# A change to a kernel

A Trainium2 kernel in raw Bass. Each change is traced through the code before it is run; then its result is given, and at the end why.

## The kernel

This version passes the check below. Parts that the changes do not touch are left out, as marked.

~~~python
from contextlib import ExitStack
import concourse.bass as bass
from concourse import mybir
ALU = mybir.AluOpType
ACT = mybir.ActivationFunctionType
F32 = mybir.dt.float32
BF16 = mybir.dt.bfloat16
FP8 = mybir.dt.float8e4
AX_X = mybir.AxisListType.X
P = 128
EPS = 1e-5
MAGIC = 1.5 * 2.0 ** 23
class Signal:
    def __init__(self, sem, per_batch, unit=1, credit=0):
        self.sem, self.per_batch, self.unit, self.credit = sem, per_batch, unit, credit
    def value(self, n, k):
        return n * (self.per_batch * self.unit) + (k + self.credit) * self.unit
def after(eng, signal, n, k=None):
    v = signal.value(n, signal.per_batch if k is None else k)
    if not isinstance(v, int) or v > 0:
        eng.wait_ge(signal.sem, v)
def decoder_layer(nc, x, ctx, wq, bq, wk, bk, wv, bv, wo, bo, w_gate, w_up, w_down, hadamard, identity, out):
    B, L, D = x.shape
    T, DK = ctx.shape[1:]
    F = w_gate.shape[0]
    DC, FC = D // P, F // P
    LT, TT = L // P, T // P
    HD = 16
    NH, NG = D // HD, DK // HD
    GQ = NH // NG
    LIN_SCALE = float(32) ** -0.5
    SLOT = 1024
    KR = 6 * HD
    KM = KR + 2
# ... lines 35 to 37 left out
    with ExitStack() as stack:
# ... lines 39 to 44 left out
        psum = stack.enter_context(nc.psum_tensor("psum", [P, 4, SLOT], F32))
# ... lines 46 to 50 left out
        wT = {m: sb(f"wT_{m}", [P, DC, D]) for m in "qkvo"}
# ... lines 52 to 67 left out
        xT, lin, elin, phik, phiq = (chunks(i) for i in range(5))
# ... lines 69 to 80 left out
        vpad = sb("vpad", [P, TT, NG, 32])
        kst = sb("kst", [P, NG, T], BF16)
        attn_mem = sb("attn_mem", [P, 8192])
        qst = attn_mem[:, 0:4096].bitcast(BF16).rearrange("p (h l) -> p h l", h=NH)
        prob = attn_mem[:, 4096:8192].rearrange("p (g t s) -> p g t s", g=2, t=TT)
        mneg = sb("mneg", [P, LT, NH])
# ... lines 87 to 104 left out
        dT = ffn_mem[:, 6144:8192].rearrange("p (c t) -> p c t", c=FC)
        hb1 = ffn_mem[:, 4096:5120].rearrange("p (l c t) -> p l c t", l=LT, c=DC)
        hb2 = ffn_mem[:, 5120:6144].rearrange("p (l c t) -> p l c t", l=LT, c=DC)
        hT = ffn_mem[:, 6144:7168].rearrange("p (c l) -> p c l", c=DC)
        hx = ffn_mem[:, 7168:8192].rearrange("p (l d) -> p l d", l=LT)
# ... lines 110 to 112 left out
        qxT = qd[:, 1024:2048].rearrange("p (c l) -> p c l", c=DC)
        qdT = sb("qdT", [P, FC, P], BF16)
        r3 = sb("r3", [P, LT, D])
        ones = r3[:, 0, 0:P]
        q_dram = nc.dram_tensor("q_dram", (3, D, L), BF16, kind="Internal").ap()
# ... lines 118 to 120 left out
        tern = [qd[:, :], qdT[:, :, :].rearrange("p c t -> p (c t)")]
        def after_apart(eng, sig, n, k=None):
            if isinstance(n, int):
                after(eng, sig, n, k)
            else:
# ... lines 126 to 146 stand in the diff
        def region(u):
            return psum[:, place[u][0], :]
        def fill_begins(pe, u, n, wait=after):
            slot = place[u][0]
            if slot in owner:
                _, batch, v = owner[slot]
                wait(pe, reader[v][0], batch, reader[v][1])
            owner[slot] = (chain[u], n, u)
        def fill_ends(mm, u):
            mm.then_inc(filled[chain[u], place[u][0]].sem, 1)
        def unit_filled(eng, u, n):
            slot, k = place[u]
            after(eng, filled[chain[u], slot], n, k + 1)
# ... lines 160 to 162 left out
        setup_reader = ["dve" if kind == "sum" or i % 2 else "act" for i, (kind, _, _) in enumerate(SETUP)]
# ... lines 164 to 174 left out
        xbo_made = signal("xbo_made", LT)
        v_made = signal("v_made", 1)
        k_parts = signal("k_parts", 4)
        kst_made = signal("kst_made", 1)
        xT_made = signal("xT_made", 1)
# ... lines 180 to 185 left out
        linT_made = signal("linT_made", 1)
# ... lines 187 to 195 left out
        neg_max = signal("neg_max", 16)
# ... lines 197 to 199 left out
        exp_made = signal("exp_made", 2 * NG)
        OT_made = signal("OT_made", NG)
# ... lines 202 to 212 left out
        qxT_made = signal("qxT_made", 1)
# ... lines 214 to 220 left out
        qd_made = signal("qd_made", 2)
# ... lines 222 to 224 left out
        y3_made = signal("y3_made", 2)
        stored = [signal(f"stored{t}", 1, 16) for t in range(LT)]
        reader.update({"kst": (kst_made, 1), "xT": (xT_made, 1), "K": (lin_made, DC), "Q": (lin_made, 2 * DC),
                       "V": (kv_made, DC), "O": (ln1, 1), "y1T": (qres_made, 1), "mT": (m1_made, 1),
                       "hT": (hT_made, 1), "hx": (hx_made, 1), "qxT": (qxT_made, 1)})
        reader.update({f"max{u}": (neg_max, u + 1) for u in range(16)})
        reader.update({f"s{u}": (exp_made, u + 1) for u in range(2 * NG)})
        reader.update({f"pv{g}": (OT_made, g + 1) for g in range(NG)})
        reader.update({f"ot{t}": (norm_step, 2 * t + 2) for t in range(LT)})
        reader.update({f"gate{j}": (sil_made, j + 1) for j in range(4)})
        reader.update({f"up{j}": (d_made, j + 1) for j in range(4)})
        reader.update({f"dT{t}{'ab'[k]}": (dT_made, 2 * t + k + 1) for t in range(LT) for k in range(2)})
        reader.update({f"H{t}{'ab'[k]}": (hd_made, 2 * t + k + 1) for t in range(LT) for k in range(2)})
        reader.update({f"qdT{t}": (qdT_made, t + 1) for t in range(LT)})
# ... lines 239 to 254 stand in the diff
            body(w, None, 0, None)
            body(w, 0, 1, None)
# ... lines 257 to 265 left out
        class Steps:
# ... lines 267 to 273 stand in the diff
                sp.dma_start(raw_sq[m], w.rearrange("(t p) d -> p t d", p=P)).then_inc(raw_in[m], 16)
                if m == 0:
                    sp.dma_start(ident[:, :], identity).then_inc(consts_in, 16)
                    sp.dma_start(had[:, :], hadamard).then_inc(consts_in, 16)
                    for j, b in enumerate((bq, bk, bv)):
                        sp.dma_start(bias[:, j, :], b.rearrange("(c p) -> p c", p=P),
                                     allow_slow_non_contiguous=True).then_inc(consts_in, 16)
                    sp.dma_start(bo_all[:, :], bo.rearrange("(o d) -> o d", o=1).broadcast_to([P, D])).then_inc(consts_in, 16)
            def load_ff(m):
# ... lines 283 to 290 stand in the diff
            load_ff(1)
# ... lines 292 to 310 stand in the diff
                        if part == 0:
                            after(sp, q_stacked, n - 1)
                        sp.dma_start(q_dram[part].rearrange("(c p) l -> p c l", p=P), qp[part])\
                            .then_inc(q_out[part].sem, 16)
                def s_mT(self, n):
                    after(sp, m0_made, n)
                    sp.dma_start(qst[KR:KR + 1, :, :], mp[:, 0, :]).then_inc(m_stacked.sem, 16)
# ... lines 318 to 324 stand in the diff
                after(sp, stored[t], B - 1)
        @block.tensor
        def _(pe):
            mm, tr = nc.tensor.matmul, nc.tensor.transpose
            pe.wait_ge(consts_in, 16 * 6)
            pe.wait_ge(consts_set, CONSTS)
            for i, (kind, m, k) in enumerate(SETUP):
# ... lines 332 to 334 left out
                slot = psum[:, i % 4, :]
                if kind == "square":
                    pe.wait_ge(raw_in[m], 16)
                    for dc in range(DC):
                        for e in range(2):
                            last = tr(slot[:, (2 * dc + e) * P:(2 * dc + e + 1) * P],
                                      raw_sq[m][:, 2 * k + e, dc * P:(dc + 1) * P], ident[:, :])
                elif kind == "sum":
                    pe.wait_ge(sums_step, 2 * (m + 1))
                    last = mm(slot[:, 0:1], ones, abtot[:, m:m + 1], start=True, stop=True)
                else:
                    pe.wait_ge(tern_made, 4 * m + k + 1)
                    o = slot.bitcast(BF16).rearrange("p (a b t) -> p a b t", a=4, b=4)
                    src = tern[(4 * m + k) % 2].rearrange("p (b a t) -> p a b t", a=4, b=4)
                    for a in range(4):
                        for b in range(4):
                            last = tr(o[:, a, b, :], src[:, a, b, :], ident16[:, :])
                last.then_inc(setup_filled, 1)
# ... lines 353 to 366 stand in the diff
                    o = region("kst").bitcast(BF16).rearrange("p (g t) -> p g t", g=NG)
                    for g in range(NG):
                        for t in range(TT):
                            last = tr(o[0:KM, g, t * P:(t + 1) * P], kst_in[:, t, g, 0:KM], ident16[:, :])
                    fill_ends(last, "kst")
                def x_load(self, n):
                    fill_begins(pe, "xT", n)
                    after(pe, x_loaded, n)
                    o = region("xT").rearrange("p (c l) -> p c l", c=DC)
                    for c in range(DC):
# ... lines 377 to 397 stand in the diff
                    o = region("y1T").rearrange("p (c l) -> p c l", c=DC)
                    for c in range(DC):
# ... lines 400 to 416 stand in the diff
                    for t in range(LT):
                        last = tr(region("mT")[0:NH, t * P:(t + 1) * P], mneg[:, t, :], ident[:, :])
                    fill_ends(last, "mT")
# ... lines 420 to 425 stand in the diff
                            last = mm(region(u)[32 * h:32 * h + 32, 0:L], vpad[:, t, g, :],
                                      prob[:, g % 2, t, h * L:(h + 1) * L], start=t == 0, stop=t == TT - 1,
                                      skip_group_check=True)
                    fill_ends(last, u)
                def s_scores(self, n, g):
                    if g == 0:
                        after(pe, m_stacked, n)
                    for t in range(TT):
                        u = f"s{2 * g + t}"
                        fill_begins(pe, u, n)
                        for h in range(0, GQ, 2):
                            last = mm(region(u)[:, h * L:(h + 2) * L], kst[0:KM, g, t * P:(t + 1) * P],
                                      qst[0:KM, GQ * g + h:GQ * g + h + 2, :], start=True, stop=True)
                        fill_ends(last, u)
                    if g:
                        self.weighted(n, g - 1)
                def s_out(self, n):
                    self.weighted(n, NG - 1)
                    after(pe, OT_made, n)
                    for t in range(LT):
                        fill_begins(pe, f"ot{t}", n)
# ... lines 447 to 453 stand in the diff
                    for c in range(DC):
# ... lines 455 to 461 stand in the diff
                        for c in range(DC):
# ... lines 463 to 469 stand in the diff
                    for c in range(DC):
                        for t in range(LT):
                            last = tr(o[:, c, t * P:(t + 1) * P], qx[:, t, c * P:(c + 1) * P], ident16[:, :])
                    fill_ends(last, "qxT")
# ... lines 474 to 480 stand in the diff
                            f0 = half * HALF + k * 512
                            for c in range(DC):
                                last = mm(region(u)[:, k * 512:(k + 1) * 512], qxT[:, c, t * P:(t + 1) * P],
                                          w[:, c, f0:f0 + 512], start=c == 0, stop=c == DC - 1)
                        fill_ends(last, u)
                def c_dT(self, n, t):
                    after(pe, fly[t], n)
                    for k in range(2):
                        u = f"dT{t}{'ab'[k]}"
                        fill_begins(pe, u, n)
                        for c in range(8):
                            last = tr(region(u)[:, c * P:(c + 1) * P], act_d[:, t, 8 * k + c, :], ident[:, :])
                        fill_ends(last, u)
                def c_H(self, n, t):
                    for k in range(2):
                        u = f"H{t}{'ab'[k]}"
                        fill_begins(pe, u, n)
                        after(pe, dT_made, n, 2 * t + k + 1)
                        for c in range(8):
                            last = mm(region(u)[:, c * P:(c + 1) * P], dT[:, 8 * k + c, :], had[:, :],
                                      start=True, stop=True)
                        fill_ends(last, u)
                def c_q(self, n, t):
                    u = f"qdT{t}"
                    fill_begins(pe, u, n)
                    after(pe, qd_made, n, t + 1)
                    for c in range(FC):
                        last = tr(region(u).bitcast(BF16)[:, c * P:(c + 1) * P], qd[:, c * P:(c + 1) * P], ident16[:, :])
                    fill_ends(last, u)
                def c_dn(self, n, t):
                    u = f"dn{t}"
                    fill_begins(pe, u, n, after_apart)
                    after_apart(pe, qdT_made, n, t + 1)
                    for c in range(FC):
# ... lines 515 to 521 stand in the diff
        def setup_copies(eng, who, copy, copy8):
            for i, (kind, m, k) in enumerate(SETUP):
# ... lines 524 to 526 left out
                slot = psum[:, i % 4, :]
                if kind == "square":
                    dst = wT["qkvo"[m]][:, :, 2 * k * P:(2 * k + 2) * P]
                    copy(dst, slot.rearrange("p (c e) -> p c e", c=DC)).then_inc(setup_read[who], 1)
                else:
                    src = slot.bitcast(BF16).rearrange("p (a f) -> p a f", a=4)
# ... lines 533 to 535 left out
        def _(act):
# ... lines 537 to 543 left out
            class Scalar(Steps):
                def s_begin(self, n):
                    unit_filled(act, "kst", n)
                    copy(kst[0:KM, :, :], region("kst").bitcast(BF16)[0:KM, :].rearrange("p (g t) -> p g t", g=NG))\
                        .then_inc(kst_made.sem, 1)
                def x_load(self, n):
                    unit_filled(act, "xT", n)
                    copy(work[:, 0, :], region("xT")).then_inc(xT_made.sem, 1)
                def linear(self, n, u, j, which):
                    unit_filled(act, u, n)
                    if which:
                        after(act, phi_made, n, 1)
                    for c in range(DC):
                        nc.scalar.activation(lin[:, c, :], region(u)[:, c * L:(c + 1) * L], ACT.Identity,
# ... lines 558 to 567 stand in the diff
                    after(act, qres_made, n)
                    copy(qp[1], qres).then_inc(q1_made.sem, 1)
                def s_mT(self, n):
                    unit_filled(act, "mT", n)
                    copy(mp[:, 0, :], region("mT")[0:NH, 0:L]).then_inc(m0_made.sem, 1)
                def s_scores(self, n, g):
                    if g >= 2:
                        unit_filled(act, f"pv{g - 2}", n)
                    for t in range(TT):
# ... lines 577 to 589 stand in the diff
                                             scale=sc[:, 3, t:t + 1]).then_inc(hx_round.sem, 1)
                    unit_filled(act, "qxT", n)
                    copy(qxT, region("qxT").bitcast(BF16)[:, 0:1024].rearrange("p (c l) -> p c l", c=DC))\
                        .then_inc(qxT_made.sem, 1)
                def c_gu(self, n, j):
                    if j == 0:
                        after(act, xscale, n)
                    unit_filled(act, f"gate{j}", n)
                    nc.scalar.activation(sil[:, j % 2, :], region(f"gate{j}"), ACT.Silu,
                                         scale=sc[:, 4, j // 2:j // 2 + 1]).then_inc(sil_made.sem, 1)
                def c_dT(self, n, t):
                    for k in range(2):
                        u = f"dT{t}{'ab'[k]}"
                        unit_filled(act, u, n)
                        copy(dT[:, 8 * k:8 * k + 8, :], region(u).rearrange("p (c t) -> p c t", c=8))\
                            .then_inc(dT_made.sem, 1)
                def c_H(self, n, t):
# ... lines 607 to 617 left out
                def c_q(self, n, t):
                    u = f"qdT{t}"
                    unit_filled(act, u, n)
                    copy(qdT[:, :, :].rearrange("p c t -> p (c t)"), region(u).bitcast(BF16)).then_inc(qdT_made.sem, 1)
            all_batches(act, Scalar())
        def butterfly(eng, ops, n, t, s):
            if s == 0:
                after(eng, d_made, n, 2 * t + 2)
            else:
                after(eng, fly[t], n, 2 * s)
            other = (act_e, act_f[:, :, :])[t]
            src, dst = (act_d[:, t, :, :], other) if s % 2 == 0 else (other, act_d[:, t, :, :])
            src, dst = (v.rearrange("p (a two b) t -> p a two (b t)", a=2 ** s, two=2) for v in (src, dst))
            for j, op in enumerate((ALU.add, ALU.subtract)):
                ops.tensor_tensor(dst[:, :, j, :], src[:, :, 0, :], src[:, :, 1, :], op).then_inc(fly[t].sem, 1)
        @block.vector
        def _(dve):
# ... lines 635 to 637 left out
            nc.vector.memset(kst_in[:, :, :, KR:], 1.0).then_inc(consts_set, 1)
# ... lines 639 to 655 left out
            def absolute_sums(m):
# ... lines 657 to 660 left out
                nc.vector.tensor_reduce(abtot[:, m:m + 1], absum[:, :], AX_X, ALU.add).then_inc(sums_step, 1)
            def read_setup(i):
# ... lines 663 to 666 left out
                slot = psum[:, i % 4, :]
                if kind == "square":
                    nc.vector.tensor_copy(wT["qkvo"[m]][:, :, 2 * k * P:(2 * k + 2) * P],
                                          slot.rearrange("p (c e) -> p c e", c=DC)).then_inc(setup_read["dve"], 1)
# ... lines 671 to 692 left out
            def statistics(n, signal_, first, r, st, m_v, ve, tiles):
# ... lines 694 to 696 left out
                for t in tiles:
                    k += 1
                    after_apart(dve, signal_, n, k)
# ... lines 700 to 704 left out
            class Vector(Steps):
                def phi(self, n, which, dst):
                    after(dve, elin_made, n, which + 1)
                    nc.vector.tensor_scalar(work[:, 2, :], work[:, 2, :], 1.0, None, ALU.min).then_inc(emin_made.sem, 1)
# ... lines 709 to 719 stand in the diff
                        nc.vector.scalar_tensor_tensor(out=phik[:, c, :], in0=region("V")[:, c * L:(c + 1) * L],
                                                       scalar=bias[:, 2, c:c + 1], in1=phik[:, c, :],
                                                       op0=ALU.add, op1=ALU.mult).then_inc(kv_made.sem, 1)
                    for c in range(DC):
                        after(dve, kv_made, n, c + 1)
                        nc.vector.tensor_tensor_scan(elin[:, c, :], phik[:, c, :], phik[:, c, :], 0.0,
                                                     ALU.add, ALU.bypass).then_inc(kvsum_made.sem, 1)
                    after(dve, kvsum_made, n)
# ... lines 728 to 734 stand in the diff
                    nc.vector.tensor_tensor(yf, region("O"), yf, ALU.add).then_inc(ln1.sem, 1)
                    after(dve, ln1, n, 1)
                    statistics(n, ln1, 1, y1, stats, mv, vare, (0, 1))
                    after(dve, rstd1, n)
                    for t in range(LT):
                        nc.vector.tensor_scalar(y1[:, t, :], y1[:, t, :], mv[:, t, 0:1], rstd[:, t:t + 1],
                                                ALU.subtract, ALU.mult).then_inc(ln1.sem, 1)
                def x_split(self, n):
                    after(dve, q0_made, n)
                    after(dve, ln1, n)
                    nc.vector.tensor_tensor(qres, region("y1T").rearrange("p (c l) -> p c l", c=DC), qp[0],
# ... lines 746 to 758 stand in the diff
                        .then_inc(m1_made.sem, 1)
                def take_weighted(self, n, g):
                    unit_filled(dve, f"pv{g}", n)
                    nc.vector.tensor_copy(OT[:, g, :], region(f"pv{g}")[:, 0:L]).then_inc(OT_made.sem, 1)
                def s_scores(self, n, g):
                    if g:
                        self.take_weighted(n, g - 1)
                def s_out(self, n):
                    self.take_weighted(n, NG - 1)
                    for t in range(LT):
                        unit_filled(dve, f"ot{t}", n)
# ... lines 770 to 774 left out
                                                rd.rearrange("p (h o) -> p h o", o=1).broadcast_to([P, NH, HD]), ALU.mult)\
                            .then_inc(norm_step.sem, 1)
# ... lines 777 to 783 stand in the diff
                    for t in range(LT):
                        nc.vector.tensor_scalar(y2[:, t, :], r2[:, t, :], fmv[:, t, 0:1], frstd[:, t:t + 1],
                                                ALU.subtract, ALU.mult).then_inc(y2_made.sem, 1)
                def scales(self, n, sig, k, s, src, size, dequant):
                    root = float(size) ** -0.5
                    nc.vector.tensor_reduce(s[0], src, AX_X, ALU.max, apply_absolute_value=True).then_inc(sig.sem, 1)
# ... lines 790 to 794 left out
                    nc.vector.tensor_scalar(s[3], s[2], 127.0 * root, None, ALU.mult).then_inc(sig.sem, 1)
# ... lines 796 to 802 stand in the diff
                    t, half = divmod(j, 2)
                    unit_filled(dve, f"up{j}", n)
                    after(dve, sil_made, n, j + 1)
# ... lines 806 to 816 stand in the diff
                                act_e.rearrange("p c t -> p (c t)"), F, (2,))
# ... lines 818 to 820 left out
                    nc.vector.tensor_scalar(qd[:, :], act_e.rearrange("p c t -> p (c t)"), MAGIC, 127.0,
                                            ALU.subtract, ALU.min).then_inc(qd_made.sem, 1)
                def c_dn(self, n, t):
                    unit_filled(dve, f"dn{t}", n)
                    after(dve, stored[t], n - 1)
                    nc.vector.scalar_tensor_tensor(out=r3[:, t, :], in0=region(f"dn{t}")[:, 0:D], scalar=ds[:, 4, t:t + 1],
# ... lines 827 to 830 left out
                    nc.vector.tensor_scalar(r3[:, t, :], r3[:, t, :], gmv[:, t, 0:1], grstd[:, t:t + 1],
                                            ALU.subtract, ALU.mult).then_inc(y3_made.sem, 1)
            all_batches(dve, Vector())
        @block.gpsimd
        def _(pool):
# ... lines 836 to 850 left out
                nc.gpsimd.tensor_tensor(dst, src, neg_half[:, 0:dst.shape[1]], ALU.pow).then_inc(sig.sem, 1)
# ... lines 852 to 858 stand in the diff
                    k = kst_in[:, :, :, :].rearrange("p t g r -> p (t g) r")
                    copy(k[:, :, 0:48].rearrange("p m (b d) -> p m b d", b=3), c.broadcast_to([P, TT * NG, 3, HD])).then_inc(k_parts.sem, 1)
                    after(pool, k_parts, n, 1)
                    nc.gpsimd.tensor_tensor(kres[:, :, :], c[:, :, 0, :], k[:, :, 0:16], ALU.subtract)\
                        .then_inc(k_parts.sem, 1)
                    after_apart(pool, k_parts, n, 2)
                    copy(k[:, :, 48:80].rearrange("p m (b d) -> p m b d", b=2),
                         kres[:, :, :].rearrange("p m (o d) -> p m o d", o=1)
                         .broadcast_to([P, TT * NG, 2, HD])).then_inc(k_parts.sem, 1)
                    after(pool, k_parts, n, 3)
                    nc.gpsimd.tensor_tensor(k[:, :, 80:96], kres[:, :, :], k[:, :, 48:64], ALU.subtract)\
                        .then_inc(k_parts.sem, 1)
                    after(pool, x_loaded, n)
                    after(pool, q0_made, n - 1)
# ... lines 873 to 892 stand in the diff
                        nc.gpsimd.tensor_tensor(hb1[:, :, 2 * j:2 * j + 2, :], y[:, :, 0:2, :], y[:, :, 2:4, :], op)\
                            .then_inc(had4.sem, 1)
                    after(pool, had4, n, 2)
                    a, b = (v.rearrange("p l (a two) t -> p (l a) two t", two=2) for v in (hb1, hb2))
# ... lines 897 to 903 stand in the diff
            all_batches(pool, Pool())
# ... lines 905 to 926 left out
~~~

## The check

Each version is built for the chip and then run in the instruction-level simulator with its race detector on. The run must end, and the outputs must be finite and agree with the reference within bounds. A version can fail by a data race, a semaphore race, a deadlock, NaN or inf, wrong values, a read of memory that it has not written, or a refusal by the build. The simulator fills memory that was never written with NaN and refuses most reads of bytes that still belong to an earlier tile.

## Change 1, to the kernel above

~~~diff
--- before.py
+++ after.py
@@ -126,21 +126,37 @@
                 v = eng.to_reg(sig.value(n, sig.per_batch if k is None else k))
                 eng.wait_ge(consts_set, CONSTS)
                 eng.wait_ge(sig.sem, v)
+        order = ["s_begin", "s_copy", "x_fetch"]
+        order += [("s_max", 0), ("s_max", 1)]
+        for j in range(4):
+            order += [("c_gu", j), ("s_max", 3 * j + 2), ("s_max", 3 * j + 3), ("s_max", 3 * j + 4)]
+        order += ["x_load", "x_prep", ("s_max", 14), ("s_max", 15), ("x_k", 0), ("x_k", 1), "s_mT", ("x_k", 2), ("x_k", 3),
+                  ("c_fly", 0), ("s_scores", 0), ("x_q", 0), ("x_q", 1), ("s_scores", 1), ("c_fly", 1), ("x_q", 2), ("x_q", 3),
+                  ("s_scores", 2), ("c_fly", 2), ("x_v", 0), ("x_v", 1), ("s_scores", 3), ("c_fly", 3), ("x_v", 2), ("x_v", 3),
+                  ("c_dT", 0), ("s_scores", 4), ("c_H", 0), ("s_scores", 5), ("x_o", 0), ("x_o", 1), ("c_dT", 1),
+                  ("c_q", 0), ("c_H", 1), ("c_dn", 0), ("s_scores", 6),
+                  "x_split", ("s_scores", 7), ("c_q", 1), ("c_dn", 1),
+                  "x_stack", "s_out", "d_ln", "d_hT", "d_hx", "d_qx"]
         S_UNITS = ["kst"] + [f"max{u}" for u in range(16)] + ["mT", "s0", "s1"]
         for g in range(1, NG):
             S_UNITS += [f"s{2 * g}", f"s{2 * g + 1}", f"pv{g - 1}"]
         S_UNITS += [f"pv{NG - 1}", "ot0", "ot1"]
-        XC_UNITS = ["hT", "xT", "hx", "K", "qxT", "Q", "V", "gate0", "up0", "gate1", "up1", "gate2", "up2", "gate3", "up3",
-                    "O", "y1T", "dT0a", "dT0b", "H0a", "H0b", "dT1a", "dT1b", "H1a", "H1b", "qdT0", "dn0", "qdT1", "dn1"]
-        X_UNITS = ("xT", "K", "Q", "V", "O", "y1T")
+        step_units = {"x_load": ["xT"], ("x_k", 0): ["K"], ("x_q", 0): ["Q"], ("x_v", 0): ["V"], ("x_o", 0): ["O"],
+                      "x_split": ["y1T"], "d_hT": ["hT"], "d_hx": ["hx"], "d_qx": ["qxT"]}
+        step_units.update({("c_gu", j): [f"gate{j}", f"up{j}"] for j in range(4)})
+        for t in range(LT):
+            step_units.update({("c_dT", t): [f"dT{t}a", f"dT{t}b"], ("c_H", t): [f"H{t}a", f"H{t}b"],
+                               ("c_q", t): [f"qdT{t}"], ("c_dn", t): [f"dn{t}"]})
+        XDC_UNITS = [(step[0] if isinstance(step, str) else step[0][0], u)
+                     for step in order for u in step_units.get(step, ())]
         chain, place, uses = {}, {}, {}
-        for base, units in ((0, S_UNITS), (2, XC_UNITS)):
-            for i, u in enumerate(units):
-                chain[u] = "S" if base == 0 else "X" if u in X_UNITS else "C"
+        for base, units in ((0, [("s", u) for u in S_UNITS]), (2, XDC_UNITS)):
+            for i, (chain_, u) in enumerate(units):
+                chain[u] = chain_
                 slot = base + i % 2
-                k = uses.get((chain[u], slot), 0)
+                k = uses.get((chain_, slot), 0)
                 place[u] = (slot, k)
-                uses[chain[u], slot] = k + 1
+                uses[chain_, slot] = k + 1
         filled = {key: signal(f"filled_{key[0]}{key[1]}", n) for key, n in uses.items()}
         reader = {}
         owner = {}
@@ -239,16 +255,10 @@
         reader.update({f"dn{t}": (ln3, 4 * t + 1) for t in range(LT)})
         block = stack.enter_context(nc.Block())
         def body(w, S, X, C):
-            order = ("c_ln", "s_begin", "c_hT", "x_load", ("s_max", 0), "c_hx", "x_k", ("s_max", 1), "c_qx", "x_q",
-                     ("s_max", 2), "x_v", ("s_max", 3), "s_mT", ("c_gu", 0), ("s_scores", 0), ("c_gu", 1), ("s_scores", 1),
-                     ("c_gu", 2), ("s_scores", 2), ("c_gu", 3), ("c_fly", 0), ("s_scores", 3), "x_o", ("c_fly", 1),
-                     ("s_scores", 4), ("c_fly", 2), ("s_scores", 5), "x_split", ("c_fly", 3), ("s_scores", 6),
-                     ("s_scores", 7), ("c_dT", 0), ("c_H", 0), "s_out", ("c_dT", 1), ("c_H", 1), ("c_q", 0), ("c_dn", 0),
-                     ("c_q", 1), ("c_dn", 1))
             steps = w.steps
             for step in order:
                 name, args = (step, ()) if isinstance(step, str) else (step[0], step[1:])
-                batch = {"s": S, "x": X, "c": C}[name[0]]
+                batch = {"x": X, "s": S, "d": S, "c": C}[name[0]]
                 if batch is not None and name in steps:
                     steps[name](batch, *args)
         def all_batches(eng, w, at_loop=None):
@@ -267,7 +277,7 @@
             @property
             def steps(self):
                 return {name: fn.__get__(self) for name, fn in type(self).__dict__.items()
-                        if name[0] in "sxc" and name[1] == "_"}
+                        if name[0] in "xsdc" and name[1] == "_"}
         @block.sync
         def _(sp):
             for m, w in enumerate((wq, wk, wv, wo)):
@@ -283,8 +293,9 @@
                 w = (w_gate, w_up, w_down)[m]
                 sp.dma_start(raw_ff[m][:, :].rearrange("p (t d) -> p t d", t=w.shape[0] // P),
                              w.rearrange("(t p) d -> p t d", p=P)).then_inc(raw_in[4 + m], 16)
-            def load_batch(n):
+            def load_x(n):
                 sp.dma_start(x_in[:, :, :], x[n].rearrange("(t p) d -> p t d", p=P)).then_inc(x_loaded.sem, 16)
+            def load_context(n):
                 sp.dma_start(c_in[:, :, :], ctx[n].rearrange("(t p) d -> p t d", p=P)).then_inc(c_loaded.sem, 16)
             load_ff(0)
             sp.wait_ge(setup_filled, 8)
@@ -292,19 +303,20 @@
             sp.wait_ge(tern_made, 4)
             load_ff(2)
             class Sync(Steps):
-                def s_begin(self, n):
+                def x_fetch(self, n):
+                    after(sp, xT_made, n - 1)
+                    after(sp, xbo_made, n - 1)
+                    load_x(n)
+                    after(sp, k_parts, n - 1)
+                    after(sp, v_made, n - 1)
+                    load_context(n)
+                def x_stack(self, n):
                     after(sp, exp_made, n - 1)
                     for part, blocks in enumerate(((0, 3, 5), (1, 4), (2,))):
                         after(sp, q_out[part], n)
                         for b in blocks:
                             sp.dma_start(qst[b * HD:(b + 1) * HD, :, :],
                                          q_dram[part].rearrange("(h d) l -> d h l", d=HD)).then_inc(q_stacked.sem, 16)
-                def x_load(self, n):
-                    after(sp, xT_made, n - 1)
-                    after(sp, xbo_made, n - 1)
-                    after(sp, k_parts, n - 1)
-                    after(sp, v_made, n - 1)
-                    load_batch(n)
                 def x_split(self, n):
                     for part, ready in enumerate((q0_made, q1_made, q2_made)):
                         after(sp, ready, n)
@@ -318,7 +330,7 @@
                     after(sp, m1_made, n)
                     sp.dma_start(qst[KR + 1:KR + 2, :, :], mp[:, 1, :]).then_inc(m_stacked.sem, 16)
                 def c_dn(self, n, t):
-                    after(sp, y3_made, n, t + 1)
+                    after_apart(sp, y3_made, n, t + 1)
                     sp.dma_start(out[n].rearrange("(t p) d -> p t d", p=P)[:, t, :], r3[:, t, :]).then_inc(stored[t].sem, 16)
             all_batches(sp, Sync())
             for t in range(LT):
@@ -353,14 +365,14 @@
             for who in ("act", "dve"):
                 pe.wait_ge(setup_read[who], setup_reader.count(who))
             class Tensor(Steps):
-                def project(self, n, u, w):
-                    fill_begins(pe, u, n)
-                    o = region(u).rearrange("p (c l) -> p c l", c=DC)
-                    for e in range(DC):
-                        for c in range(DC):
-                            last = mm(o[:, e, :], wT[w][:, c, e * P:(e + 1) * P], xT[:, c, :],
-                                      start=c == 0, stop=c == DC - 1)
-                    fill_ends(last, u)
+                def project(self, n, u, w, e):
+                    if e == 0:
+                        fill_begins(pe, u, n)
+                    for c in range(DC):
+                        last = mm(region(u)[:, e * L:(e + 1) * L], wT[w][:, c, e * P:(e + 1) * P], xT[:, c, :],
+                                  start=c == 0, stop=c == DC - 1)
+                    if e == DC - 1:
+                        fill_ends(last, u)
                 def s_begin(self, n):
                     fill_begins(pe, "kst", n)
                     after(pe, k_parts, n)
@@ -377,21 +389,23 @@
                         for t in range(LT):
                             last = tr(o[:, c, t * P:(t + 1) * P], x_in[:, t, c * P:(c + 1) * P], ident[:, :])
                     fill_ends(last, "xT")
-                def x_k(self, n):
-                    after(pe, xT_made, n)
-                    self.project(n, "K", "k")
-                def x_q(self, n):
-                    self.project(n, "Q", "q")
-                def x_v(self, n):
-                    self.project(n, "V", "v")
-                def x_o(self, n):
-                    fill_begins(pe, "O", n)
-                    after(pe, linT_made, n)
-                    for t in range(LT):
-                        for c in range(DC):
-                            last = mm(region("O")[:, t * D:(t + 1) * D], lin[:, c, t * P:(t + 1) * P], wT["o"][:, c, :],
-                                      start=c == 0, stop=c == DC - 1)
-                    fill_ends(last, "O")
+                def x_k(self, n, e):
+                    if e == 0:
+                        after(pe, xT_made, n)
+                    self.project(n, "K", "k", e)
+                def x_q(self, n, e):
+                    self.project(n, "Q", "q", e)
+                def x_v(self, n, e):
+                    self.project(n, "V", "v", e)
+                def x_o(self, n, t):
+                    if t == 0:
+                        fill_begins(pe, "O", n)
+                        after(pe, linT_made, n)
+                    for c in range(DC):
+                        last = mm(region("O")[:, t * D:(t + 1) * D], lin[:, c, t * P:(t + 1) * P], wT["o"][:, c, :],
+                                  start=c == 0, stop=c == DC - 1)
+                    if t == LT - 1:
+                        fill_ends(last, "O")
                 def x_split(self, n):
                     fill_begins(pe, "y1T", n)
                     after(pe, ln1, n)
@@ -400,17 +414,16 @@
                         for t in range(LT):
                             last = tr(o[:, c, t * P:(t + 1) * P], y1[:, t, c * P:(c + 1) * P], ident[:, :])
                     fill_ends(last, "y1T")
-                def s_max(self, n, j):
-                    if j == 0:
+                def s_max(self, n, u):
+                    if u == 0:
                         after(pe, q_stacked, n)
                         after(pe, kst_made, n)
-                    for u in range(4 * j, 4 * j + 4):
-                        t, g = divmod(u, NG)
-                        fill_begins(pe, f"max{u}", n)
-                        for h in range(GQ):
-                            last = mm(region(f"max{u}")[:, h * T:(h + 1) * T], qst[0:KR, GQ * g + h, t * P:(t + 1) * P],
-                                      kst[0:KR, g, :], start=True, stop=True)
-                        fill_ends(last, f"max{u}")
+                    t, g = divmod(u, NG)
+                    fill_begins(pe, f"max{u}", n)
+                    for h in range(GQ):
+                        last = mm(region(f"max{u}")[:, h * T:(h + 1) * T], qst[0:KR, GQ * g + h, t * P:(t + 1) * P],
+                                  kst[0:KR, g, :], start=True, stop=True)
+                    fill_ends(last, f"max{u}")
                 def s_mT(self, n):
                     fill_begins(pe, "mT", n)
                     after(pe, neg_max, n)
@@ -420,6 +433,8 @@
                 def weighted(self, n, g):
                     u = f"pv{g}"
                     fill_begins(pe, u, n)
+                    if g == 0:
+                        after(pe, v_made, n)
                     after(pe, exp_made, n, 2 * g + 2)
                     for t in range(TT):
                         for h in range(GQ):
@@ -447,7 +462,7 @@
                         for g in range(NG):
                             last = tr(region(f"ot{t}")[:, g * P:(g + 1) * P], OT[:, g, t * P:(t + 1) * P], ident[:, :])
                         fill_ends(last, f"ot{t}")
-                def c_hT(self, n):
+                def d_hT(self, n):
                     fill_begins(pe, "hT", n)
                     after(pe, had4, n)
                     o = region("hT").rearrange("p (c l) -> p c l", c=DC)
@@ -455,7 +470,7 @@
                         for t in range(LT):
                             last = tr(o[:, c, t * P:(t + 1) * P], hb2[:, t, c, :], ident[:, :])
                     fill_ends(last, "hT")
-                def c_hx(self, n):
+                def d_hx(self, n):
                     fill_begins(pe, "hx", n)
                     after(pe, hT_made, n)
                     for t in range(LT):
@@ -463,7 +478,7 @@
                             last = mm(region("hx")[:, t * D + c * P:t * D + (c + 1) * P], hT[:, c, t * P:(t + 1) * P],
                                       had[:, :], start=True, stop=True)
                     fill_ends(last, "hx")
-                def c_qx(self, n):
+                def d_qx(self, n):
                     fill_begins(pe, "qxT", n)
                     after(pe, qx_made, n)
                     o = region("qxT").bitcast(BF16)[:, 0:1024].rearrange("p (c l) -> p c l", c=DC)
@@ -474,7 +489,7 @@
                 def c_gu(self, n, j):
                     t, half = divmod(j, 2)
                     if j == 0:
-                        after(pe, qxT_made, n)
+                        after_apart(pe, qxT_made, n)
                     for u, w in ((f"gate{j}", gateT), (f"up{j}", upT)):
                         fill_begins(pe, u, n, after_apart)
                         for k in range(2):
@@ -515,7 +530,7 @@
                         last = mm(region(u)[:, 0:D], qdT[:, c, :], downT[:, c, :], start=c == 0, stop=c == FC - 1)
                     fill_ends(last, u)
             def at_loop(i):
-                ahead = {"S": 0, "X": 1, "C": -1}
+                ahead = {"x": 1, "s": 0, "d": 0, "c": -1}
                 for slot, (ch, _, u) in owner.items():
                     owner[slot] = (ch, (B - 2 if i is None else i - 1) + ahead[ch], u)
             all_batches(pe, Tensor(), at_loop)
@@ -558,10 +573,12 @@
                                              bias=bias[:, j, c:c + 1]).then_inc(lin_made.sem, 1)
                     after(act, lin_made, n, DC * (which + 1))
                     exp(work[:, 2, :], work[:, 1, :]).then_inc(elin_made.sem, 1)
-                def x_k(self, n):
-                    self.linear(n, "K", 1, 0)
-                def x_q(self, n):
-                    self.linear(n, "Q", 0, 1)
+                def x_k(self, n, e):
+                    if e == DC - 1:
+                        self.linear(n, "K", 1, 0)
+                def x_q(self, n, e):
+                    if e == DC - 1:
+                        self.linear(n, "Q", 0, 1)
                 def x_split(self, n):
                     unit_filled(act, "y1T", n)
                     copy(qp[0], region("y1T").rearrange("p (c l) -> p c l", c=DC)).then_inc(q0_made.sem, 1)
@@ -577,13 +594,13 @@
                         unit_filled(act, f"s{2 * g + t}", n)
                         exp(prob[:, g % 2, t, :], region(f"s{2 * g + t}"), scale=1.0 / HD ** 0.5)\
                             .then_inc(exp_made.sem, 1)
-                def c_hT(self, n):
+                def d_hT(self, n):
                     unit_filled(act, "hT", n)
                     copy(hT, region("hT").rearrange("p (c l) -> p c l", c=DC)).then_inc(hT_made.sem, 1)
-                def c_hx(self, n):
+                def d_hx(self, n):
                     unit_filled(act, "hx", n)
                     copy(hx, region("hx").rearrange("p (l d) -> p l d", l=LT)).then_inc(hx_made.sem, 1)
-                def c_qx(self, n):
+                def d_qx(self, n):
                     after(act, xscale, n, 4)
                     for t in range(LT):
                         nc.scalar.activation(hx[:, t, :], hx[:, t, :], ACT.Identity, bias=magic[:, 0:1],
@@ -709,11 +726,15 @@
                     after(dve, emin_made, n, which + 1)
                     nc.vector.scalar_tensor_tensor(out=work[:, dst, :], in0=work[:, 1, :], scalar=0.0, in1=work[:, 2, :],
                                                    op0=ALU.max, op1=ALU.add).then_inc(phi_made.sem, 1)
-                def x_k(self, n):
-                    self.phi(n, 0, 3)
-                def x_q(self, n):
-                    self.phi(n, 1, 4)
-                def x_v(self, n):
+                def x_k(self, n, e):
+                    if e == DC - 1:
+                        self.phi(n, 0, 3)
+                def x_q(self, n, e):
+                    if e == DC - 1:
+                        self.phi(n, 1, 4)
+                def x_v(self, n, e):
+                    if e < DC - 1:
+                        return
                     unit_filled(dve, "V", n)
                     after(dve, phi_made, n)
                     for c in range(DC):
@@ -728,7 +749,9 @@
                     nc.vector.scalar_tensor_tensor(out=work[:, 1, :], in0=work[:, 4, :], scalar=LIN_SCALE,
                                                    in1=work[:, 2, :], op0=ALU.mult, op1=ALU.mult)\
                         .then_inc(linT_made.sem, 1)
-                def x_o(self, n):
+                def x_o(self, n, t):
+                    if t < LT - 1:
+                        return
                     unit_filled(dve, "O", n)
                     after(dve, xbo_made, n)
                     yf = y1[:, :, :].rearrange("p l d -> p (l d)")
@@ -746,13 +769,12 @@
                                             ALU.subtract).then_inc(qres_made.sem, 1)
                     after(dve, q1_made, n)
                     nc.vector.tensor_tensor(qp[2], qres, qp[1], ALU.subtract).then_inc(q2_made.sem, 1)
-                def s_max(self, n, j):
-                    for u in range(4 * j, 4 * j + 4):
-                        t, g = divmod(u, NG)
-                        unit_filled(dve, f"max{u}", n)
-                        nc.vector.tensor_reduce(mneg[:, t, GQ * g:GQ * (g + 1)],
-                                                region(f"max{u}").rearrange("p (h t) -> p h t", h=GQ), AX_X, ALU.max,
-                                                negate=True).then_inc(neg_max.sem, 1)
+                def s_max(self, n, u):
+                    t, g = divmod(u, NG)
+                    unit_filled(dve, f"max{u}", n)
+                    nc.vector.tensor_reduce(mneg[:, t, GQ * g:GQ * (g + 1)],
+                                            region(f"max{u}").rearrange("p (h t) -> p h t", h=GQ), AX_X, ALU.max,
+                                            negate=True).then_inc(neg_max.sem, 1)
                 def s_mT(self, n):
                     after(dve, m0_made, n)
                     nc.vector.tensor_tensor(mp[:, 1, :], region("mT")[0:NH, 0:L], mp[:, 0, :], ALU.subtract)\
@@ -777,7 +799,7 @@
                         after(dve, norm_step, n, 2 * t + 2)
                         after(dve, res_made, n)
                         nc.vector.tensor_tensor(r2[:, t, :], att[:, :], r2[:, t, :], ALU.add).then_inc(r2_made.sem, 1)
-                def c_ln(self, n):
+                def d_ln(self, n):
                     after(dve, r2_made, n)
                     statistics(n, ln2, 0, r2, fstats, fmv, fvare, (0, 1))
                     after(dve, rstd2, n)
@@ -796,7 +818,7 @@
                     for j, m in enumerate(dequant):
                         nc.vector.tensor_scalar(s[4 + j], s[1], 1.0 / 127.0, wscale[:, m:m + 1], ALU.mult, ALU.mult)\
                             .then_inc(sig.sem, 1)
-                def c_hx(self, n):
+                def d_hx(self, n):
                     after(dve, hx_made, n)
                     self.scales(n, xscale, 0, [sc[:, j, :] for j in range(6)], hx, D, (0, 1))
                 def c_gu(self, n, j):
@@ -806,11 +828,11 @@
                     nc.vector.scalar_tensor_tensor(out=act_d[:, t, 8 * half:8 * half + 8, :].rearrange("p c t -> p (c t)"),
                                                    in0=region(f"up{j}"), scalar=sc[:, 5, t:t + 1], in1=sil[:, j % 2, :],
                                                    op0=ALU.mult, op1=ALU.mult).then_inc(d_made.sem, 1)
-                def c_qx(self, n):
+                def d_qx(self, n):
                     after(dve, hx_round, n)
                     nc.vector.tensor_scalar(qx, hx, MAGIC, 127.0, ALU.subtract, ALU.min).then_inc(qx_made.sem, 1)
                 def c_fly(self, n, s):
-                    butterfly(dve, nc.vector, n, 1, s)
+                    butterfly(dve, nc.vector, n, 0, s)
                 def c_H(self, n, t):
                     after(dve, hd_made, n, 2 * t + 2)
                     self.scales(n, dscale, 5 * t, [ds[:, j, t:t + 1] for j in range(5)],
@@ -852,7 +874,7 @@
             pool.wait_ge(consts_set, CONSTS)
             pool.wait_ge(consts_in, 16 * 6)
             class Pool(Steps):
-                def x_load(self, n):
+                def x_prep(self, n):
                     after_apart(pool, c_loaded, n)
                     after(pool, kst_made, n - 1)
                     c = c_in[:, :, :].rearrange("p t (g o d) -> p (t g) o d", o=1, d=HD)
@@ -873,20 +895,23 @@
                     for t in range(LT):
                         nc.gpsimd.tensor_tensor(y1[:, t, :], x_in[:, t, :], bo_all[:, :], ALU.add)\
                             .then_inc(xbo_made.sem, 1)
-                def s_begin(self, n):
+                def s_copy(self, n):
                     after(pool, y2_made, n - 1)
                     after_apart(pool, ln1, n)
                     copy(r2[:, :, :], y1[:, :, :]).then_inc(res_made.sem, 1)
                     after_apart(pool, OT_made, n - 1)
                     copy(vpad[:, :, :, 0:HD].rearrange("p t g d -> p (t g) d"),
                          c_in[:, :, :].rearrange("p t (g d) -> p (t g) d", d=HD)).then_inc(v_made.sem, 1)
-                def x_o(self, n):
+                def x_o(self, n, t):
+                    if t < LT - 1:
+                        return
                     after(pool, ln1, n, 6)
                     inverse_root(rstd[:, :], vare[:, :], rstd1)
-                def c_ln(self, n):
+                def d_ln(self, n):
                     after(pool, ln2, n, 5)
                     inverse_root(frstd[:, :], fvare[:, :], rstd2)
-                def c_hT(self, n):
+                def d_hT(self, n):
+                    after(pool, qd_made, n - 1)
                     after(pool, y2_made, n)
                     y = y2[:, :, :].rearrange("p l (c t) -> p l c t", c=DC)
                     for j, op in enumerate((ALU.add, ALU.subtract)):
@@ -897,7 +922,7 @@
                     for j, op in enumerate((ALU.add, ALU.subtract)):
                         nc.gpsimd.tensor_tensor(b[:, :, j, :], a[:, :, 0, :], a[:, :, 1, :], op).then_inc(had4.sem, 1)
                 def c_fly(self, n, s):
-                    butterfly(pool, nc.gpsimd, n, 0, s)
+                    butterfly(pool, nc.gpsimd, n, 1, s)
                 def c_dn(self, n, t):
                     after(pool, ln3, n, 4 * t + 4)
                     inverse_root(grstd[:, t:t + 1], gvare[:, t:t + 1], rstd3)
~~~

### Trace

1. The hunks, in order.
 - Unit tables: `order` becomes one list, `XDC_UNITS` is derived from it, and chains become x, s, d, c.
 - `body`: the old order goes; d steps take batch S.
 - `Steps`: the filter becomes "xsdc".
 - Sync: `x_fetch` (x_in, c_in) and `x_stack` (qst) replace `x_load` and `s_begin`; `c_dn` waits with `after_apart`.
 - Tensor: projections, `x_o` and `s_max` are split; `weighted` gains a `v_made` wait; c_hT, c_hx and c_qx become d steps; `at_loop` is rekeyed.
 - Scalar and Vector: the matching renames; work sits on the last part of a split x step; Vector's `c_fly` takes t=0.
 - Pool: x_prep, s_copy, d_ln, d_hT with a `qd_made` wait; `c_fly` takes t=1.

2. Shapes. `slot.rearrange("p (c e) -> p c e", c=DC)` into 2*P columns gives 1024 = DC*256, so DC=4 and D=512. hb1 gives LT=2, hence L=256. NH=32. A score matmul pair fills `h*L` of 1024, so GQ=4 and NG=8. The list has x_k, x_q and x_v at 0..3, x_o at 0..1, and s_scores at 0..7. s_max runs 0,1; then 2,3,4; 5,6,7; 8,9,10; 11,12,13; then 14,15. Every part appears once.

3. Slots. XDC runs: gate0(2), up0(3), through up3(3), xT(2), K(3), Q(2), V(3), dT0a(2), dT0b(3), H0a(2), H0b(3), O(2), dT1a(3), dT1b(2), qdT0(3), H1a(2), H1b(3), dn0(2), y1T(3), qdT1(2), dn1(3), hT(2), hx(3), qxT(2). That is 29 units, so qxT and the next gate0 share slot 2. Is that refill guarded? `owner` holds qxT, and `at_loop` gives d the batch `i - 1`; the previous trip ran d with S = i-1. Slot 3 holds hx, also d. On the first loop trip, i=2, the owner is batch 1, made by `body(w, 1, 2, 0)`. After the loop the base is B-2. The table is right.

4. The `filled` counts. For x: xT slot 2 k=0, K slot 3 k=0, Q k=1, V k=1, O slot 2 k=2, y1T slot 3 k=2. All six belong to one batch in a trip, so `n*per_batch + k + 1` matches. Chains c and d now differ in batch, and each has its own semaphore. Without the split, a trip would mix batches.

5. Accumulation. K's e=0 and e=1 share a bank (256 columns each), and each e finishes its four matmuls before the next `start`. s_mT between x_k 1 and 2 writes slots 0 or 1. PSUM's clearing rule in the Trainium skill covers one bank, so another slot is unaffected.

6. Loads. `x_fetch` for X=n+1 waits on `xT_made`, `xbo_made` of n, then `k_parts`, `v_made` of n. Can c_in be overwritten under `s_copy`? The copy reads c_in and raises `v_made`, and it precedes x_fetch in the order; its own waits (`y2_made n-1`, `ln1 n`, `OT_made n-1`) concern work already issued. The x load no longer implies `v_made`, so the route by which PE learned of vpad is gone; the new `after(pe, v_made, n)` at g=0 restores it.

7. qst. `x_stack` for n+1 waits on all of `exp_made` n. The last exps need the last score matmuls, so the reads of qst, the max units included, are over. It stands after s_scores 7, so SP does not wait on a later step. Next trip `s_max` 0 waits on `q_stacked`. In `x_split`, SP waits on `q_stacked n-1`, raised one trip before. The bytes of the qp pieces are next written only after K, which PE fills after its own `q_stacked` wait; that holds off overwriting the DMA source.

8. The shared FFN memory. hT and hx alias dT (6144:8192); hb1 and hb2 occupy 4096:6144, where act_e's definition is left out but the added wait fits it. Does d_hT write over act_e while c_H t=1 of n-1 reads it? `after(pool, qd_made, n - 1)` asks for both qd writes, the last act_e reads. At n=0 its value is 0 and no wait is emitted. ACT's hT write follows the hT fill, issued on PE after c_H 1; matmuls complete in program order, so dT is read by then.

9. Results carried over the trip boundary. qxT lives in qd[1024:2048]. qd is next written by DVE in c_H 0, which follows H0, after every gate and up matmul. qx overwrites qd after hx_round, downstream of PE's c_q 1 transposes. sc is rewritten in d_hx after DVE has waited on all four `sil_made`. y2 is read by c_dn of n-1, and DVE waits on `ln3` between that read and d_ln's write of n; pool's y2 reads of the old batch feed had4, hT and thus the later gates. hx is read by DVE before qx_made, long before the next dT copy.

10. Butterfly exchange. DVE t=0 needs `d_made` 2, uses act_e and raises fly[0]; pool t=1 needs 4, uses act_f and raises fly[1]. Each stage waits on `2 * s`, and PE c_dT waits on the full count. Can DVE write act_e while PE reads hb2? DVE has waited on `up0`, which PE issued after the hT transposes. One engine raises each semaphore.

11. Deadlock. c_q 0 now stands before c_H 1. PE c_q 0 waits on `qd_made` 1, from DVE c_H 0, fed by ACT c_H 0; all three stand earlier. It also makes H1 follow the qd read. dT1b waits on O's reader `ln1` 1, first in DVE x_o 1, earlier again. dn1 waits on y1T's `qres_made`; hx waits on `ln3` 5 from c_dn 1. SP c_dn 0 needs y3 from c_dn 0, and x_split comes later. Every wait looks backward.

12. y1. x_prep writes it after `q0_made n-1`; s_copy read it earlier on pool, and pool's own `k_parts` waits in x_prep, before the write, cover that read. DVE x_o waits on `xbo_made`. mp's placement and all_batches are left out, as are ACT's c_H waits; no printed line contradicts them.

13. Forecast: the riskiest new access is hb1 written at the end of a trip beside C's act_e, closed by `after(pool, qd_made, n - 1)`; vpad's read is closed by the `v_made` wait. No fault follows from the printed lines, so the version is expected to pass. The doubt that remains is in aliases left out.

Verdict before the run: it passes the check (chance of passing: 83 in 100).

### Result

The version passed the check.

## Why change 1 passed

A near version failed with a data race:

~~~text
RaceCondition: Single-core race (core 0)
READ(vpad) without proper synchronization with prior op WRITE(vpad) which is Pool instruction #376, but this READ is only synchronized with Pool instructions through #374.
Prior Instruction I-4881 :  PL TensorScalarPtr wait:S[OT_made]>=120 out=[dt.float32@vpad_set:[[512, 128], [32, 16], [1, 16]]] in=[dt.float32@c_in_set:[[256, 128], [1, 256]], 1] op0=AluOpType.mult reverse0=False op1=AluOpType.bypass reverse1=False apply_transpose=False is_tensor_scalar_addr=False is_scalar_tensor_tensor=False is_tensor_tensor_scan=False negate_second_output=False  update:S[v_made]++1
[cut]
~~~

From that version to this one:

~~~diff
--- before.py
+++ after.py
@@ -434,4 +434,6 @@
                     u = f"pv{g}"
                     fill_begins(pe, u, n)
+                    if g == 0:
+                        after(pe, v_made, n)
                     after(pe, exp_made, n, 2 * g + 2)
                     for t in range(TT):
~~~

The place where the near version breaks is the read of `vpad`. Pool's `s_copy` writes it and raises `v_made`; PE reads it in `weighted`. `after(pe, v_made, n)` at g == 0 orders that pair, and the later groups follow it on the same queue.

In the near version only this wait is missing, and its message names the pair: PE's READ(vpad) is ordered through Pool #374, while the write is #376.

The failing write waits for `S[OT_made]>=120`. With 8 per batch and `after_apart(pool, OT_made, n - 1)`, that is n = 15, likely the last batch (B is not printed). While a next batch exists, SP's `x_fetch` waits on `v_made` before it issues `s_mT`, whose `m_stacked` PE awaits at `s_scores` 0. Without a next batch `x_fetch` does not run, and this cover goes.

The earlier kernel had a second cover: Pool ran `s_begin` before `c_hT`, and PE awaited `had4` before any score. The new order puts `d_hT` after `s_out`, too late. The deciding rule, from the message, is that a read must be synchronized with the write before it.

The other moved buffers hold too: `after(pool, qd_made, n - 1)` precedes the `hb1` writes, and `at_loop` gives the d units batch i - 1.

The trace in hindsight. Step 6 decided it by naming the `v_made` wait in `weighted`. Its "the route by which PE learned of vpad is gone" is false: the x load stopped carrying `v_made`, but SP still awaits it in `x_fetch` ahead of `s_mT`, so `m_stacked` carries it to PE whenever a next batch is fetched. The gap is a batch with no successor, and the older `had4` cover was missed.

Steps 8, 9 and 12 leaned on left-out definitions (`act_e`, `qx`, `mp`) and on left-out waits. The pass settles them for the simulator. A chip run: not run. The slot list of 29 units and the reader counts recount correctly.

To carry over. When steps move between pipeline stages, recheck each cross-engine read whose order came indirectly through another engine's queue, and do it also for the last batch, where the next batch's steps, and the waits in them, do not run.
